# A change to a kernel

A Trainium2 kernel in raw Bass. Each change is traced through the code before it is run; then its result is given, and at the end why.

## The inputs

The reference program's inputs, by name, type and shape:

~~~text
x: float32 [6250, 256]
src: int32 [206250]
dst: int32 [206250]
edge_attr_3: float32 [206250, 3]
L0_gnn_W: float32 [256, 256]
L0_gnn_a_src: float32 [8, 32]
L0_gnn_a_dst: float32 [8, 32]
L0_gnn_edge_W: float32 [256, 3]
L0_gnn_edge_b: float32 [256]
L0_gnn_bias: float32 [256]
L0_mix_W_qkv: float32 [256, 384]
L0_mix_W_out: float32 [128, 256]
L0_mix_b_out: float32 [256]
L0_ffn_Wr: float32 [256, 8]
L0_ffn_br: float32 [8]
L0_ffn_W1: float32 [8, 256, 512]
L0_ffn_b1: float32 [8, 512]
L0_ffn_W2: float32 [8, 512, 256]
L0_ffn_b2: float32 [8, 256]
L0_ffn_gamma: float32 [256]
L0_ffn_beta: float32 [256]
~~~

## The kernel

This version passes the check below. Parts that the changes do not touch are left out, as marked.

~~~python
from contextlib import ExitStack
import math
import concourse.bass as bass
from concourse import mybir
F32 = mybir.dt.float32
BF16 = mybir.dt.bfloat16
I32 = mybir.dt.int32
ALU = mybir.AluOpType
ACT = mybir.ActivationFunctionType
AX = mybir.AxisListType
N, D = 6250, 256
E = 206250
H, DH = 8, 32
T = 125
NT = N // T
ET = E // T
K = 128
KC = D // K
HB = DH + 1
HD = H * HB
HR = HD + H
SR = HD + H
J = 15
GE = J * T
G = E // GE
# ... lines 26 to 32 stand in the diff
EK = 32
NP = 3
QK = 128
# ... lines 36 to 40 left out
CH = 2 * T
NCH = N // CH
LOADS = 10
# ... lines 44 to 49 stand in the diff
              L0_ffn_br, L0_ffn_W1, L0_ffn_b1, L0_ffn_W2, L0_ffn_b2, L0_ffn_gamma, L0_ffn_beta, out):
    assert N % T == 0 and E % GE == 0 and NT % 2 == 0 and NCH % 2 == 1 and G % 2 == 0 and W <= 2 * T
    node_table = nc.dram_tensor("node_table", (N, HR), F32, kind="Internal").ap()
    state_table = nc.dram_tensor("state_table", (N + 2 * T, SR), F32, kind="Internal").ap()
    window_table = nc.dram_tensor("window_table", (N + 2 * T, NP * HD), BF16, kind="Internal").ap()
    with ExitStack() as ctx:
        ctx.enter_context(nc.allow_non_contiguous_dma(reason="weights of a few hundred elements"))
        def sb(name, shape, dt=F32):
            return ctx.enter_context(nc.sbuf_tensor(name, shape, dt))
        def sem(name):
            return ctx.enter_context(nc.semaphore(name))
        X = sb("X", [T, NT, D])
        xnT = sb("xnT", [K, KC, N])
        lent = xnT[:, :, :].rearrange("p k n -> p (k n)")
# ... lines 64 to 66 left out
        def later(rows, shape, pattern, **sizes):
            nonlocal taken
            size = int(math.prod(shape))
            taken += size
            assert taken <= NT * 2 * QK
            return shared[0:rows, taken - size:taken].rearrange(pattern, **sizes)
        early = sb("early", [K, 4168])
        early_taken = 0
        def place(rows, shape, dt=F32, pattern=None, **sizes):
            nonlocal early_taken
            words = -(-int(math.prod(shape)) * (2 if dt == BF16 else 4) // 4)
            early_taken += words
            assert early_taken <= 4168
            view = early[0:rows, early_taken - words:early_taken]
            view = view if dt == F32 else view.bitcast(dt)
            return view.rearrange(pattern, **sizes) if pattern else view
        ident = sb("ident", [K, K])
# ... lines 84 to 135 left out
        same, apart, before = (later(T, [T], "p f -> p f") for _ in range(3))
# ... lines 137 to 147 left out
        to_i = sb("to_i", [T, 1], I32)
        taken = 0
# ... lines 150 to 156 stand in the diff
        nat_ok = sb("nat_ok", [G, 1])
        nat_loc = sb("nat_loc", [G, 1])
        nat_str = sb("nat_str", [G, 1])
        base_i = sb("base_i", [1, G], I32)
        straddle = sb("straddle", [1, G + 1])
        ok = sb("ok", [1, 2])
        ok_i = sb("ok_i", [1, 1], I32)
        last_hot = sb("last_hot", [W, G])
        iota_p = sb("iota_p", [W, 1])
        C = G * J
# ... lines 167 to 174 stand in the diff
        M = later(T, [2, J, W], "p (b j w) -> p b j w", b=2, j=J)
        MT_mem = sb("MT_mem", [W, 2 * J * T + 10], BF16)
        zpad = MT_mem[0:T, 0:NP * HD]
        init_row = MT_mem[0:T, NP * HD:NP * HD + 2 * SR].bitcast(F32)
        MT = MT_mem[:, 0:2 * J * T].rearrange("p (b j e) -> p b j e", b=2, j=J)
        nat_f = MT_mem[0:G, 0:2 * (GE + 2)].bitcast(F32)
        iota_w = sb("iota_w", [T, W])
        e0 = sb("e0", [1, W])
        src_g = sb("src_g", [T, 2, J], I32)
# ... lines 184 to 210 stand in the diff
        crow = sb("crow", [1, HD])
        taken = 0
        W1 = later(K, [TOP, KC, FF], "p (n k f) -> p n k f", n=TOP, k=KC)
        W2 = later(K, [TOP, FC, D], "p (n c f) -> p n c f", n=TOP, c=FC)
        hid = later(K, [2, TOP * FC, CH], "p (b j e) -> p b j e", b=2, j=TOP * FC)
        agg = later(T, [2, D], "p (b f) -> p b f", b=2)
        b2 = later(1, [TOP, D], "p (b f) -> p b f", b=TOP)
# ... lines 218 to 239 left out
        bank = [ctx.enter_context(nc.psum_tensor(f"bank{i}", [K, 512], F32)) for i in range(8)]
# ... lines 241 to 245 left out
        s_const = sem("s_const")
# ... lines 247 to 255 left out
        s_xnT = sem("s_xnT")
        s_xnTs = sem("s_xnTs")
        s_xnTr = sem("s_xnTr")
        s_rows = sem("s_rows")
# ... lines 260 to 267 left out
        s_ctx = sem("s_ctx")
# ... lines 269 to 271 left out
        s_mix = sem("s_mix")
        s_mixed = sem("s_mixed")
        s_passed = sem("s_passed")
# ... lines 275 to 287 left out
        g_done = sem("g_done")
        f_nat = [sem(f"f_nat{i}") for i in range(4)]
        f_natd = sem("f_natd")
# ... lines 291 to 293 left out
        f_ok = sem("f_ok")
        f_pad = sem("f_pad")
        f_wst = [sem(f"f_wst{i}") for i in range(2)]
        s_wp = sem("s_wp")
        s_wv = sem("s_wv")
# ... lines 299 to 305 stand in the diff
        f_ET = sem("f_ET")
        f_eaT = sem("f_eaT")
# ... lines 308 to 311 left out
        f_hd = sem("f_hd")
        f_relu = sem("f_relu")
# ... lines 314 to 326 stand in the diff
        f_C5 = sem("f_C5")
        f_craw = sem("f_craw")
# ... lines 329 to 332 left out
        s_x1 = sem("s_x1")
        s_yr = sem("s_yr")
        s_yT = sem("s_yT")
# ... lines 336 to 343 left out
        s_l2 = sem("s_l2")
        s_yrow, s_z = sem("s_yrow"), sem("s_z")
        s_zst, s_zmv, s_zvar, s_zsd, s_zr = (sem(n) for n in ("s_zst", "s_zmv", "s_zvar", "s_zsd", "s_zr"))
        s_n1, s_n2, s_n3, s_res = (sem(n) for n in ("s_n1", "s_n2", "s_n3", "s_res"))
# ... lines 348 to 364 stand in the diff
        COLUMNS_ACT = [n for n in range(len(column_batches)) if n not in COLUMNS_VEC]
        COLV, COLA = len(COLUMNS_VEC), len(COLUMNS_ACT)
        column_read = [(f_colv, COLUMNS_VEC.index(n) + 1) if n in COLUMNS_VEC else (f_cola, COLUMNS_ACT.index(n) + 1)
# ... lines 368 to 374 stand in the diff
            weight_loads = [
                (Wg[:, :, :], L0_gnn_W.rearrange("(k p) i -> p k i", p=K)),
# ... lines 377 to 379 left out
                (Wenc0[3:4, :], L0_gnn_edge_b.unsqueeze(0)),
# ... lines 381 to 478 left out
        def _(po):
# ... lines 480 to 492 left out
            po.memset(zrow[:, :], 0.0).then_inc(s_const, 1)
            po.iota(spare[:, :], pattern=[[0, 1]], base=N, channel_multiplier=1,
                    allow_small_or_imprecise_dtypes=True).then_inc(s_const, 1)
            po.iota(iota_p[:, :], pattern=[[0, 1]], base=0, channel_multiplier=1,
                    allow_small_or_imprecise_dtypes=True).then_inc(s_const, 1)
            po.iota(iota_w[:, :], pattern=[[1, W]], base=0, channel_multiplier=0,
                    allow_small_or_imprecise_dtypes=True).then_inc(s_const, 1)
            po.memset(identb[:, :], 0.0).then_inc(s_const, 1)
            po.memset(WencP[:, :], 0.0).then_inc(s_const, 1)
            po.memset(ew_parts[:, :, :, :], 0.0).then_inc(s_const, 1)
# ... lines 503 to 514 stand in the diff
            po.affine_select(out=ident[:, :], in_=ident[:, :], compare_op=ALU.not_equal, fill=1.0,
                             base=0, pattern=[[-1, K]], channel_multiplier=1).then_inc(s_const, 1)
            po.affine_select(out=identb[:, :], in_=identb[:, :], compare_op=ALU.not_equal, fill=1.0,
                             base=0, pattern=[[-1, K]], channel_multiplier=1).then_inc(s_const, 1)
            po.memset(e0[:, 0:1], 1.0).then_inc(s_const, 1)
            po.memset(es[:, 0:J, 18:21], 1.0).then_inc(s_const, 1)
            po.affine_select(out=lower[:, :], in_=lower[:, :], compare_op=ALU.is_gt, fill=0.0,
                             base=0, pattern=[[-1, T]], channel_multiplier=1).then_inc(s_const, 1)
            po.affine_select(out=tri8[:, :, :], in_=tri8[:, :, :], compare_op=ALU.is_gt, fill=0.0,
                             base=0, pattern=[[1, X8], [-1, X8]], channel_multiplier=0).then_inc(s_const, 1)
# ... lines 525 to 581 left out
            def in_groups():
                def gathers(g, par, piece):
                    po.wait_ge(f_agg, VN * g + piece + 1)
                    po.sem_inc(s_passed, 1)
                    for j in range(VT * piece, VT * piece + VT):
                        po.indirect_dma_start(out=Gr[:, par, j, :], out_offset=None, in_=node_table,
                                              in_offset=bass.IndirectOffsetOnAxis(ap=src_g[:, par, j:j + 1], axis=0)
                                              ).then_inc(f_G[par], 16)
                def attributes(g):
# ... lines 591 to 596 left out
                    po.sem_inc(s_passed, 1)
                    po.tensor_tensor(es_res[:, :, :], ea_g, es[:, 0:J, 0:3], ALU.subtract).then_inc(f_esp, 1)
                    po.wait_ge(f_esp, 5 * g + 2)
                    po.sem_inc(s_passed, 1)
                    po.tensor_copy(es[:, 0:J, 6:9], es_res[:, :, :]).then_inc(f_esp, 1)
                    po.wait_ge(f_esp, 5 * g + 3)
                    po.sem_inc(s_passed, 1)
                    po.tensor_tensor(es_res[:, :, :], es_res[:, :, :], es[:, 0:J, 6:9], ALU.subtract).then_inc(f_esp, 1)
                    po.wait_ge(f_esp, 5 * g + 4)
                    po.sem_inc(s_passed, 1)
# ... lines 607 to 630 stand in the diff
                    group(2 * i + 1, 1)
                group(G - 2, 0)
                group(G - 1, 1, last=True)
            po.wait_ge(f_colv, COLV)
            po.wait_ge(f_cola, COLA)
            po.wait_ge(f_ok, 4)
            grouped = po.value_load(ok_i[0:1, 0:1], min_val=0, max_val=1)
            with po.If(grouped == 1):
                in_groups()
            with po.Else():
# ... lines 641 to 647 stand in the diff
            for ki in range(KC):
                for kh in range(KC):
                    mm = pe.transpose(bank[ki][:, kh * K:(kh + 1) * K], Wg[:, kh, ki * K:(ki + 1) * K], ident[:, :])
                mm.then_inc(s_setup_pe, 1)
            for ki in range(KC):
                for kh in range(KC):
                    mm = pe.matmul(bank[2 + ki][:, 0:2 * H], Wg[:, kh, ki * K:(ki + 1) * K], a_blocks[:, kh, :],
                                   start=(kh == 0), stop=(kh == KC - 1))
                mm.then_inc(s_setup_pe, 1)
            for ki in range(KC):
                mm = pe.transpose(bank[4][:, ki * K:(ki + 1) * K], Wqkv[:, ki, 0:QK], ident[:, :])
            mm.then_inc(s_setup_pe, 1)
            pe.wait_ge(s_ewp, 15)
            for k in range(KC):
                mm = pe.transpose(bank[5][:, k * K // 2:(k + 1) * K // 2].bitcast(BF16),
# ... lines 663 to 665 left out
            def turn(t, par):
                pe.wait_ge(s_xn, t + 1)
                pe.wait_ge(s_xnTs, t + 1)
                for k in range(KC):
                    mm = pe.transpose(bank[par][:, k * T:(k + 1) * T], xn[:, par, k * K:(k + 1) * K], ident[0:T, 0:T])
                mm.then_inc(s_xnT, 1)
            def node_rows(t, par):
# ... lines 673 to 678 left out
                for k in range(KC):
                    mm = pe.matmul(bank[4 + par][0:T, 0:2 * QK], xnTs[:, par, k, :], Wqkv[:, k, QK:3 * QK],
# ... lines 681 to 740 left out
            for n, (kind, dest, sources, scale) in enumerate(column_batches):
# ... lines 742 to 744 left out
                for k, source in enumerate(sources):
                    mm = pe.transpose(bank[n % 4][0:T, k * G:(k + 1) * G], source, idg)
# ... lines 747 to 749 left out
            def any_order():
                with pe.Fori(0, ET) as t:
# ... lines 752 to 759 left out
                    for b in range(2):
                        mm = pe.matmul(bank[3 + b][0:T, 0:4 * T], ones[0:T, 0:T],
                                       spread[:, 4 * b:4 * b + 4, :].rearrange("p h e -> p (h e)"), start=True, stop=True)
                    mm.then_inc(g_p, 1)
# ... lines 764 to 766 left out
            def in_groups():
                enc, spread_h, mt, sums, small, turned = bank[0:2], bank[2:4], bank[4], bank[5], bank[6], bank[7]
                def turn_attributes(g, n):
                    pe.wait_ge(f_es, 4 * g + 4)
                    pe.wait_ge(f_eaT, g + 1)
                    pe.wait_ge(f_craw, g + 1)
# ... lines 773 to 779 stand in the diff
                    pe.wait_ge(f_MT, BN * gx + b + 1)
                    for k in range(BT):
                        mm = pe.transpose(mt[:, k * T:(k + 1) * T], M[:, px, BT * b + k, :], ident[0:T, 0:T])
                    mm.then_inc(f_MTp, 1)
                def tile(gx, px, kx, j):
                    if j == 0:
                        pe.wait_ge(f_eaT, gx + 2)
                        pe.wait_ge(f_win[px], 16 * kx + 16)
# ... lines 788 to 791 left out
                    pe.matmul(enc[n][0:T, 0:HD], eaTg[EK * q:EK * (q + 1), px, j // EQ, :],
                              WencP[EK * q:EK * (q + 1), :], start=True, stop=True).then_inc(f_enc, 1)
                    pe.wait_ge(f_prod, J * gx + j + 1)
                    for part in range(NP):
                        mm = pe.matmul(spread_h[n][0:T, 0:HD], MT[:, px, j, :], win[:, px, part, :],
                                       start=(part == 0), stop=(part == NP - 1))
# ... lines 798 to 824 stand in the diff
                        pe.wait_ge(f_P, gy + 1)
                    for j in range(VT * piece, VT * piece + VT):
                        mm = pe.matmul(sums[:, 0:HD], M[:, py, j, :], Gr[:, py, j, 0:HD], start=(j == 0), stop=False)
                    if piece == VN - 1:
# ... lines 829 to 864 stand in the diff
                    step(2 * i + 1, 1, i, 2 * i, 0, i)
                    step(2 * i + 2, 0, i + 1, 2 * i + 1, 1, i)
                step(G - 1, 1, G // 2 - 1, G - 2, 0, G // 2 - 1, last=True)
                step(None, None, None, G - 1, 1, G // 2 - 1)
            pe.wait_ge(f_ok, 4)
# ... lines 870 to 874 left out
            with pe.Fori(0, NT // 2) as i:
                for par in range(2):
# ... lines 877 to 879 left out
                    for k in range(KC):
                        mm = pe.transpose(bank[par][:, k * T:(k + 1) * T], xn[:, par, k * K:(k + 1) * K], ident[0:T, 0:T])
                    mm.then_inc(s_yT, 1)
            pe.wait_ge(s_ysum, 1)
            for k in range(KC):
                mm = pe.matmul(bank[2][0:1, 0:X8], ysum[:, k:k + 1], Wr[:, k, :], start=(k == 0), stop=(k == KC - 1))
# ... lines 886 to 891 left out
            def hidden(c, cp):
                for j in range(TOP * FC):
                    n, f = j // FC, j % FC
                    pe.wait_ge(s_hid, TOP * FC * c + j + 1)
                    for k in range(KC):
                        mm = pe.matmul(bank[j % 4][:, 0:CH], W1[:, n, k, f * K:(f + 1) * K],
# ... lines 898 to 917 left out
        def _(ac):
# ... lines 919 to 947 left out
            with ac.Fori(0, NT // 10) as i:
                ac.wait_ge(s_kshift, i + 1)
                for j in range(10):
                    t = 10 * i + j
                    ac.wait_ge(s_ctx, t + 1)
                    ac.activation(kexp[:, j % 2, :], KV[:, bass.ds(t, 1), 0:QK].rearrange("p a f -> p (a f)"),
                                  ACT.Exp).then_inc(s_kexp, 1)
            def any_order():
                with ac.Fori(0, ET) as t:
                    ac.wait_ge(g_v, v_done("shift", t))
                    ac.activation(ew[:, :], shifted[:, :], ACT.Exp).then_inc(g_ew, 1)
            def in_groups():
                enc, mt, sums, turned = bank[0:2], bank[4], bank[5], bank[7]
                def attributes(g):
                    ac.wait_ge(f_ET, g + 1)
                    par = attributes.par
# ... lines 964 to 970 stand in the diff
                                  mt[:, 0:BT * T].rearrange("p (k e) -> p k e", k=BT), ACT.Copy).then_inc(f_MT, 1)
                def encode(gx, px, j):
                    n = (px + j) % 2
                    ac.wait_ge(f_enc, J * gx + j + 1)
                    ac.wait_ge(f_prod, J * gx + j + 1)
                    ac.activation(er[:, n, :], enc[n][0:T, 0:HD], ACT.Relu).then_inc(f_relu, 1)
                def step(gx, px, kx, gy, py, ky, last=False):
                    if gx is not None:
                        onehot(gx, px, 0)
                        onehot(gx, px, 1)
                    for j in range(J):
                        if gx is not None:
# ... lines 983 to 993 stand in the diff
                        if gx is not None and j == 10 and not last:
# ... lines 995 to 1001 stand in the diff
                attributes(0)
                step(0, 0, 0, None, None, None)
# ... lines 1004 to 1006 left out
                step(G - 1, 1, G // 2 - 1, G - 2, 0, G // 2 - 1, last=True)
# ... lines 1008 to 1047 left out
                    roots(2 * i + cp)
            roots(NCH - 1)
# ... lines 1050 to 1056 stand in the diff
                ve.sem_inc(s_passed, 1)
                for j in range(PER_LOAD):
                    ve.bn_stats(stats[:, j, :], X[:, bass.ds(PER_LOAD * part + j, 1), :]
                                .rearrange("p a f -> p (a f)")).then_inc(s_stats, 1)
                ve.wait_ge(s_stats, PER_LOAD * (n + 1))
                ve.sem_inc(s_passed, 1)
# ... lines 1063 to 1238 left out
            def in_groups():
                spread_h, small, turned = bank[2:4], bank[6], bank[7]
# ... lines 1241 to 1246 left out
                def product(gx, px, j):
# ... lines 1248 to 1250 left out
                    ve.wait_ge(f_red, J * gx + j + 1)
                    ve.tensor_tensor(pr[:, n, :], er[:, n, :], spread_h[n][0:T, 0:HD], ALU.mult).then_inc(f_prod, 1)
                def add_up(gx, px, j):
                    n = (px + j) % 2
                    ve.wait_ge(f_prod, J * gx + j + 3)
                    ve.tensor_reduce(al[:, px, j, :], pr[:, n, :].rearrange("p (h b) -> p h b", h=H), AX.X,
                                     ALU.add).then_inc(f_red, 1)
                def scores(gy, py, ky):
                    ve.wait_ge(f_red, J * gy + J + 2)
# ... lines 1260 to 1312 stand in the diff
                    ve.tensor_tensor(rows[:, :, :, 0:DH], rows[:, :, :, 0:DH],
                                     rows[:, :, :, DH:HB].broadcast_to([T, VT, H, DH]), ALU.mult).then_inc(f_v, 1)
                def carried(gy):
                    ve.wait_ge(f_fac, gy + 1)
# ... lines 1317 to 1359 stand in the diff
                    step(2 * i + 2, 0, i + 1, 2 * i + 1, 1, i)
                step(G - 1, 1, G // 2 - 1, G - 2, 0, G // 2 - 1, last=True)
                step(None, None, None, G - 1, 1, G // 2 - 1)
            steps = 0
            def did(ins, s=f_natd):
                nonlocal steps
                ins.then_inc(s, 1)
                steps += 1
                ve.wait_ge(s, steps)
# ... lines 1369 to 1374 left out
            did(ve.tensor_copy(nat_f[:, 1:GE + 1], nat_dst[:, :].bitcast(I32)))
            did(ve.tensor_copy(nat_nextf[:, :], nat_next[:, :]))
            did(ve.tensor_tensor(nat_dst[:, 0:GE - 1], nat_f[:, 2:GE + 1], nat_f[:, 1:GE], ALU.subtract))
            did(ve.tensor_reduce(nat_gap[:, 0:1], nat_dst[:, 0:GE - 1], AX.X, ALU.min))
            did(ve.tensor_tensor(nat_gap[:, 1:2], nat_nextf[:, :], nat_f[:, GE:GE + 1], ALU.subtract))
            did(ve.tensor_tensor(nat_str[:, :], nat_nextf[:, :], nat_f[:, GE:GE + 1], ALU.is_equal))
            did(ve.tensor_tensor(nat_loc[:, :], nat_f[:, GE:GE + 1], nat_f[:, 1:2], ALU.subtract))
# ... lines 1382 to 1389 stand in the diff
            ve.wait_ge(f_rows, 1)
            ve.tensor_reduce(ok[:, 0:1], bank[6][0:1, 0:G], AX.X, ALU.min).then_inc(f_natd, 1)
            ve.wait_ge(f_natd, NAT_STEPS + 1)
# ... lines 1393 to 1398 stand in the diff
                ve.wait_ge(f_turn, n + 1)
                kind, dest, _, scale = column_batches[n]
                ve.tensor_scalar(dest, bank[n % 4][0:T, 0:G * dest.shape[1]].rearrange("p (j g) -> p j g", g=G),
                                 scale, None, ALU.mult).then_inc(f_colv, 1)
            ve.wait_ge(f_cola, COLA)
            ve.wait_ge(f_colv, COLV)
            ve.wait_ge(f_ok, 4)
# ... lines 1406 to 1467 left out
                done(ve.tensor_scalar(r["first"][:, :], r["rank"][:, :], float(n), None, ALU.is_equal))
# ... lines 1469 to 1541 left out
~~~

## The check

Each version is built for the chip and then run in the instruction-level simulator with its race detector on. The run must end, and the outputs must be finite and agree with the reference within bounds. A version can fail by a data race, a semaphore race, a deadlock, NaN or inf, wrong values, a read of memory that it has not written, or a refusal by the build. The simulator fills memory that was never written with NaN and refuses most reads of bytes that still belong to an earlier tile. The race detector takes semaphore waits and drains, with what follows from them, as order. Queue order serves between TensorE's matmuls and transposes, except in the row-tile case below; on another engine it does not order a compute instruction's write after an earlier compute instruction's read, whatever the distance. It also counts as data races, when nothing orders them, two engines on one PSUM bank and 32-partition quadrant, reads included; two matmuls from different row tiles of one tiling mode into one bank and quadrant; and two Pool instructions in which different Q7 cores both read or both write the same 16 partitions, the cores being counted from each operand's start partition. A wait on an engine's compute instruction covers its earlier compute instructions. Most reads of SBUF or PSUM bytes last written under another tensor's name are refused, padding included.

## Change 1, to the kernel above

~~~diff
--- before.py
+++ after.py
@@ -26,7 +26,7 @@
 W = 128
 BT = 3
 BN = J // BT
-VT = 5
+VT = 3
 VN = J // VT
 EQ = 4
 EB = (J + EQ - 1) // EQ
@@ -44,6 +44,8 @@
 PER_LOAD = NT // LOADS
 EPS = 1e-5
 LOW = -3.0e38
+BREAK = -1.0e38
+JR = J + 1
 CAPACITY = float(math.ceil(N * 1.25 / X8))
 def gps_block(nc, x, src, dst, edge_attr_3, L0_gnn_W, L0_gnn_a_src, L0_gnn_a_dst, L0_gnn_edge_W,
               L0_gnn_edge_b, L0_gnn_bias, L0_mix_W_qkv, L0_mix_W_out, L0_mix_b_out, L0_ffn_Wr,
@@ -150,7 +152,7 @@
         nat_src = later(G, [GE], "p f -> p f")
         nat_dst = later(G, [GE], "p f -> p f")
         nat_ea = later(G, [3 * GE], "p f -> p f")
-        nat_new = later(G, [GE + 1], "p f -> p f")
+        nat_new = later(G, [GE], "p f -> p f")
         nat_next = sb("nat_next", [G, 1], I32)
         nat_nextf = sb("nat_nextf", [G, 1])
         nat_gap = sb("nat_gap", [G, 4])
@@ -167,8 +169,14 @@
         col_src = lent[0:T, 0:C].bitcast(I32)
         col_loc = lent[0:T, C:2 * C]
         col_new = lent[0:T, 2 * C:3 * C]
-        col_last = lent[0:T, 3 * C:4 * C]
+        rows_at = 3 * C
+        any_new = lent[0:1, rows_at:rows_at + H * JR + 1]
+        end_row = lent[0:1, rows_at + 256:rows_at + 256 + H * JR]
+        head_row = lent[0:1, rows_at + 512:rows_at + 512 + H * JR]
+        into_f = lent[0:1, rows_at + 768:rows_at + 768 + H * JR]
+        into_b = lent[0:1, rows_at + 1024:rows_at + 1024 + H * JR + 1]
         col_ea = lent[0:T, 4 * C:7 * C]
+        assert 1024 + H * JR < C and H * JR == K
         taken = 0
         early_taken = 0
         Gr = later(T, [2, J, HR], "p (b j f) -> p b j f", b=2, j=J)
@@ -184,27 +192,25 @@
         win = place(W, [2, NP, HD], BF16, "p (b n f) -> p b n f", b=2, n=NP)
         es = sb("es", [T, EB * EQ, EK], BF16)
         es_res = sb("es_res", [T, J, 3])
-        penB = sb("penB", [T, J, H])
+        penB = sb("penB", [T, H, JR])
         eaTg = place(K, [2, EB, T], BF16, "p (b q e) -> p b q e", b=2, q=EB)
-        penT = place(J * H, [2, T], F32, "p (b e) -> p b e", b=2)
+        penT = place(K, [2, T + 1], F32, "p (b e) -> p b e", b=2)
         er = place(T, [2, HD], F32, "p (b f) -> p b f", b=2)
         pr = place(T, [2, HD], F32, "p (b f) -> p b f", b=2)
         al = place(T, [2, J, H], F32, "p (b j h) -> p b j h", b=2, j=J)
         alx = place(T, [J, H], F32, "p (j h) -> p j h", j=J)
-        alL = place(T, [J, H], F32, "p (j h) -> p j h", j=J)
-        Fs = place(J * H, [T])
-        Fm = sb("Fm", [T, 2, J, H + 1])
-        cmr = sb("cmr", [1, H + 1])
-        pres = sb("pres", [W, J + 1])
-        wmx = place(W, [J + 1, H], F32, "p (j h) -> p j h", h=H)
-        mW = sb("mW", [W, H])
-        mWr = sb("mWr", [W, H])
-        mWp = sb("mWp", [W, H, NP], BF16)
-        mE = place(T, [J * H])
+        alL = place(T, [H, JR], F32, "p (h k) -> p h k", h=H)
+        by_tile = alL.rearrange("p h k -> p k h")[:, 0:J, :]
+        run_f = place(K, [T])
+        run_b = place(K, [T])
+        ends = sb("ends", [K, 2])
+        into = sb("into", [K, 2])
+        c_old = sb("c_old", [1, H])
+        part_from = sb("part_from", [1, G + 1])
         dsh = place(T, [J * H])
         hot = sb("hot", [W, 2])
         Ps = place(W, [2, HD], F32, "p (b f) -> p b f", b=2)
-        c_raw = sb("c_raw", [1, SR])
+        c_raw = sb("c_raw", [1, HD])
         c_dif = sb("c_dif", [1, H])
         c_fac = sb("c_fac", [1, H])
         c_fs = sb("c_fs", [1, H])
@@ -299,7 +305,6 @@
         f_es = sem("f_es")
         f_esp = sem("f_esp")
         f_src = sem("f_src")
-        f_last = sem("f_last")
         f_hot = sem("f_hot")
         f_G = [sem(f"f_G{i}") for i in range(2)]
         f_win = [sem(f"f_win{i}") for i in range(2)]
@@ -314,13 +319,17 @@
         f_prod = sem("f_prod")
         f_red = sem("f_red")
         f_al0, f_al = sem("f_al0"), sem("f_al")
-        f_C1, f_scan, f_C2, f_Fm = sem("f_C1"), sem("f_scan"), sem("f_C2"), sem("f_Fm")
-        f_cm = sem("f_cm")
+        f_C1 = sem("f_C1")
+        f_C2 = sem("f_C2")
         f_C3 = sem("f_C3")
+        f_C4 = sem("f_C4")
         f_w = sem("f_w")
-        f_C4 = sem("f_C4")
-        f_mE, f_dsh, f_exp = sem("f_mE"), sem("f_dsh"), sem("f_exp")
-        f_dif, f_fac, f_fs, f_crow = sem("f_dif"), sem("f_fac"), sem("f_fs"), sem("f_crow")
+        MAX_STEPS = ("old least lead fwd bwd head breaks endrow headrow across_f across_b first dif clamp "
+                     "into again_f again_b both shift").split()
+        def w_done(name, g):
+            return len(MAX_STEPS) * g + len(MAX_STEPS) + MAX_STEPS.index(name) + 1
+        f_exp = sem("f_exp")
+        f_fac, f_fs, f_crow = sem("f_fac"), sem("f_fs"), sem("f_crow")
         f_v = sem("f_v")
         f_agg = sem("f_agg")
         f_P = sem("f_P")
@@ -348,17 +357,18 @@
         s_out = [sem(f"s_out{i}") for i in range(2)]
         f_eaTb = sem("f_eaTb")
         NAT_STEPS = 15
+        MESSAGES_AT, SUM_AT = (6, 8, 10, 12, 13), (8, 10, 12, 13, 14)
+        START = 9
         column_batches = []
         def batches(kind, dest, sources, scale=1.0):
             for a in range(0, len(sources), 4):
                 part = sources[a:a + 4]
                 column_batches.append((kind, dest[:, a:a + len(part), :], part, scale))
-        def tiles_of(nat, at=0):
-            return [nat[:, j * T + at:(j + 1) * T + at] for j in range(J)]
+        def tiles_of(nat):
+            return [nat[:, j * T:(j + 1) * T] for j in range(J)]
         batches("src", col_src.rearrange("p (g j) -> p j g", j=J), tiles_of(nat_src))
         batches("loc", col_loc.rearrange("p (g j) -> p j g", j=J), tiles_of(nat_dst))
-        batches("new", col_new.rearrange("p (g j) -> p j g", j=J), tiles_of(nat_new), LOW)
-        batches("last", col_last.rearrange("p (g j) -> p j g", j=J), tiles_of(nat_new, 1))
+        batches("new", col_new.rearrange("p (g j) -> p j g", j=J), tiles_of(nat_new), BREAK)
         batches("ea", col_ea.rearrange("p (g m) -> p m g", m=3 * J),
                 [nat_ea[:, 3 * T * j + c:3 * T * (j + 1):3] for j in range(J) for c in range(3)])
         COLUMNS_VEC = [n for n, b in enumerate(column_batches) if b[0] == "src" or n % 2]
@@ -368,7 +378,7 @@
                        for n in range(len(column_batches))]
         block = ctx.enter_context(nc.Block())
         WEIGHT_LOADS = 15
-        CONSTS = 35
+        CONSTS = 34
         @block.sync
         def _(sp):
             x_tiles = x.rearrange("(t p) f -> p t f", p=T)
@@ -503,12 +513,11 @@
             po.memset(zpad[:, :], 0.0).then_inc(s_const, 1)
             po.memset(e0[:, :], 0.0).then_inc(s_const, 1)
             po.memset(es[:, :, :], 0.0).then_inc(s_const, 1)
-            po.memset(c_raw[:, :], 0.0).then_inc(s_const, 1)
             po.memset(straddle[:, :], 0.0).then_inc(s_const, 1)
             po.memset(nat_next[:, :], N).then_inc(s_const, 1)
             po.iota(r["num"][:, :], pattern=[[1, X8]], base=0, channel_multiplier=0,
                     allow_small_or_imprecise_dtypes=True).then_inc(s_const, 1)
-            n = 21
+            n = 20
             po.wait_ge(s_init, 1)
             po.memset(init_row[:, HD:SR], LOW).then_inc(s_init, 1)
             po.wait_ge(s_const, n)
@@ -607,24 +616,27 @@
                     po.tensor_copy(es[:, 0:J, 12:15], es_res[:, :, :]).then_inc(f_esp, 1)
                     for at, of in ((3, 0), (9, 0), (15, 6)):
                         po.tensor_copy(es[:, 0:J, at:at + 3], es[:, 0:J, of:of + 3]).then_inc(f_es, 1)
-                    po.tensor_copy(penB[:, :, :], col_new[:, bass.ds(J * g, J)].unsqueeze(2)
-                                   .broadcast_to([T, J, H])).then_inc(f_es, 1)
+                    po.tensor_copy(penB[:, :, 0:J], col_new[:, bass.ds(J * g, J)].unsqueeze(1)
+                                   .broadcast_to([T, H, J])).then_inc(f_es, 1)
                 zero = 0
                 def group(g, par, last=False):
                     po.wait_ge(f_agg, VN * g + 1)
                     po.sem_inc(s_passed, 1)
                     po.tensor_copy(src_g[:, par, :], col_src[:, bass.ds(J * g, J)]).then_inc(f_src, 1)
-                    po.tensor_copy(Fm[:, par, :, H:H + 1], col_last[:, bass.ds(J * g, J)].unsqueeze(2)
-                                   ).then_inc(f_last, 1)
                     po.wait_ge(f_src, g + 1)
                     gathers(g, par, 0)
                     if not last:
                         attributes(g + 1)
-                    gathers(g, par, 1)
-                    gathers(g, par, 2)
+                    for piece in range(1, VN):
+                        gathers(g, par, piece)
                     po.wait_ge(f_craw, g + 2)
                     po.sem_inc(s_passed, 1)
                     po.tensor_copy(hot[:, par:par + 1], last_hot[:, bass.ds(g, 1)]).then_inc(f_hot, 1)
+                for buffer, value in ((hot[:, 1:2], 0.0), (Ps[:, 1, :], 0.0), (into_f, 0.0),
+                                      (into_b, 0.0), (any_new, BREAK), (penB[:, :, :], BREAK), (alL[:, :, :], 0.0),
+                                      (penT[:, 0, T:T + 1], 0.0), (penT[:, 1, T:T + 1], 0.0)):
+                    po.memset(buffer, value).then_inc(f_hot, 1)
+                po.wait_ge(f_hot, START)
                 attributes(zero)
                 with po.Fori(0, G // 2 - 1) as i:
                     group(2 * i, 0)
@@ -641,7 +653,7 @@
                 any_order()
         @block.tensor
         def _(pe):
-            for s, credit in ((s_xnT, 2), (s_rows, 2), (s_ctx, 2), (s_mix, 2), (s_yT, 2), (s_l2, 4), (f_hd, 2 * J), (f_agg, 6)):
+            for s, credit in ((s_xnT, 2), (s_rows, 2), (s_ctx, 2), (s_mix, 2), (s_yT, 2), (s_l2, 4), (f_hd, 2 * J), (f_agg, 2 * VN)):
                 pe.sem_inc(s, credit)
             pe.wait_ge(s_const, CONSTS)
             pe.wait_ge(s_wload, WEIGHT_LOADS * 16)
@@ -773,7 +785,7 @@
                     for b in range(EB):
                         pe.transpose(turned[:, 64 * b:64 * b + 64].bitcast(BF16)[:, 0:T],
                                      es[:, EQ * b:EQ * b + EQ, :].rearrange("p j r -> p (j r)"), identb[0:T, 0:T])
-                    pe.transpose(turned[0:J * H, 256:256 + T], penB[:, :, :].rearrange("p j h -> p (j h)"),
+                    pe.transpose(turned[:, 256:256 + T], penB[:, :, :].rearrange("p h k -> p (h k)"),
                                  ident[0:T, 0:T]).then_inc(f_ET, 1)
                 def turn_onehot(gx, px, b):
                     pe.wait_ge(f_M, BN * gx + b + 1)
@@ -798,27 +810,22 @@
                     mm.then_inc(f_hd, 1)
                 def scores_to_rows(gy):
                     pe.wait_ge(f_al, gy + 1)
-                    pe.wait_ge(f_mE, gy + 1)
-                    pe.transpose(small[0:J * H, 0:T], alL[:, :, :].rearrange("p j h -> p (j h)"),
-                                 ident[0:T, 0:T]).then_inc(f_C1, 1)
-                def maxima_to_columns(gy):
-                    pe.wait_ge(f_scan, gy + 1)
-                    pe.transpose(small[0:T, 0:J * H], Fs[:, :], ident[0:J * H, 0:J * H]).then_inc(f_C2, 1)
-                def maxima_by_window_row(gy, py):
-                    pe.wait_ge(f_Fm, gy + 1)
-                    pe.wait_ge(f_last, gy + 1)
-                    pe.wait_ge(f_cm, 2 * gy + 2)
-                    for j in range(J):
-                        pe.matmul(small[:, (H + 1) * j:(H + 1) * (j + 1)], M[:, py, j, :], Fm[:, py, j, :],
-                                  start=True, stop=True)
-                    pe.matmul(small[:, (H + 1) * J:(H + 1) * (J + 1)], e0[:, :], cmr[:, :],
-                              start=True, stop=True).then_inc(f_C3, 1)
-                def maxima_to_edges(gy, py):
-                    pe.wait_ge(f_w, 8 * gy + 8)
-                    for j in range(J):
-                        mm = pe.matmul(small[0:T, H * NP * j:H * NP * (j + 1)], MT[:, py, j, :],
-                                       mWp[:, :, :].rearrange("p h n -> p (h n)"), start=True, stop=True)
-                    mm.then_inc(f_C4, 1)
+                    pe.wait_ge(f_w, w_done("shift", gy) - len(MAX_STEPS))
+                    pe.transpose(small[:, 0:T], alL[:, :, :].rearrange("p h k -> p (h k)"), ident[0:T, 0:T])
+                    pe.wait_ge(f_w, w_done("least", gy))
+                    pe.transpose(small[0:1, 384:384 + K], ends[:, 1:2], ident[:, :]).then_inc(f_C1, 1)
+                def ends_to_row(gy):
+                    pe.wait_ge(f_w, w_done("head", gy))
+                    pe.transpose(small[0:1, 128:128 + K], run_f[:, T - 1:T], ident[:, :])
+                    pe.transpose(small[0:1, 256:256 + K], ends[:, 0:1], ident[:, :]).then_inc(f_C2, 1)
+                def into_to_columns(gy):
+                    pe.wait_ge(f_w, w_done("across_b", gy))
+                    for n, row in enumerate((into_f, into_b[:, 1:K + 1])):
+                        mm = pe.transpose(small[:, 126 + n:127 + n], row, ident[0:1, 0:1])
+                    mm.then_inc(f_C3, 1)
+                def maxima_to_edges(gy):
+                    pe.wait_ge(f_w, w_done("both", gy))
+                    pe.transpose(small[0:T, 0:K], run_f[:, :], ident[:, :]).then_inc(f_C4, 1)
                 def add_messages(gy, py, piece):
                     pe.wait_ge(f_v, VN * gy + piece + 1)
                     if piece == 0:
@@ -829,36 +836,35 @@
                         pe.wait_ge(f_crow, gy + 1)
                         mm = pe.matmul(sums[:, 0:HD], e0[:, :], crow[:, :], start=False, stop=True)
                     mm.then_inc(f_agg, 1)
-                def last_node(gy, py, turned_read):
-                    pe.wait_ge(f_P, gy + 2)
-                    pe.wait_ge(f_hot, gy + 1)
-                    pe.wait_ge(f_eaT, turned_read)
-                    pe.matmul(turned[0:1, 0:HD], hot[:, py:py + 1], Ps[:, py, :], start=True, stop=True)
-                    pe.matmul(turned[0:1, HD:SR], hot[:, py:py + 1], mW[:, :], start=True, stop=True).then_inc(f_C5, 1)
+                def last_node_before(gy, py):
+                    pe.wait_ge(f_P, gy + 1)
+                    pe.wait_ge(f_hot, gy + START)
+                    pe.wait_ge(f_eaT, gy + 2)
+                    pe.matmul(turned[0:1, 0:HD], hot[:, 1 - py:2 - py], Ps[:, 1 - py, :],
+                              start=True, stop=True).then_inc(f_C5, 1)
                 def step(gx, px, kx, gy, py, ky, last=False):
-                    if gx is not None:
-                        turn_onehot(gx, px, 0)
                     if gy is not None:
                         scores_to_rows(gy)
                     if gx is not None:
+                        turn_onehot(gx, px, 0)
                         turn_onehot(gx, px, 1)
                     for j in range(J):
                         if gx is not None:
                             tile(gx, px, kx, j)
+                        if gy is not None and j == 1:
+                            ends_to_row(gy)
                         if gy is not None and j == 2:
-                            maxima_to_columns(gy)
+                            into_to_columns(gy)
                         if gx is not None and j in (2, 5, 8):
                             turn_onehot(gx, px, j // 3 + 2)
                         if gy is not None and j == 4:
-                            maxima_by_window_row(gy, py)
+                            maxima_to_edges(gy)
                         if gy is not None and j == 6:
-                            maxima_to_edges(gy, py)
+                            last_node_before(gy, py)
                         if gx is not None and j == 10 and not last:
                             turn_attributes(gx + 1, gx + 2)
-                        if gy is not None and j in (10, 12, 14):
-                            add_messages(gy, py, (j - 10) // 2)
-                    if gy is not None:
-                        last_node(gy, py, G + 1 if last or gx is None else gy + 4)
+                        if gy is not None and j in SUM_AT:
+                            add_messages(gy, py, SUM_AT.index(j))
                 turn_attributes(0, 1)
                 step(0, 0, 0, None, None, None)
                 with pe.Fori(0, G // 2 - 1) as i:
@@ -964,7 +970,7 @@
                     ac.activation(eaTg[:, par, :, :],
                                   turned[:, 0:64 * EB].bitcast(BF16).rearrange("p (b e) -> p b e", b=EB)[:, :, 0:T],
                                   ACT.Copy).then_inc(f_eaTb, 1)
-                    ac.activation(penT[:, par, :], turned[0:J * H, 256:256 + T], ACT.Copy).then_inc(f_eaT, 1)
+                    ac.activation(penT[:, par, 0:T], turned[:, 256:256 + T], ACT.Copy).then_inc(f_eaT, 1)
                 def onehot(gx, px, b):
                     ac.wait_ge(f_MTp, BN * gx + b + 1)
                     ac.activation(MT[:, px, BT * b:BT * (b + 1), :],
@@ -983,11 +989,11 @@
                             encode(gx, px, j)
                         if gx is not None and j in (2, 5, 8):
                             onehot(gx, px, j // 3 + 2)
+                        if gy is not None and j == 4:
+                            ac.wait_ge(f_w, w_done("clamp", gy))
+                            ac.activation(c_fac[:, :], c_dif[:, :], ACT.Exp).then_inc(f_fac, 1)
                         if gy is not None and j == 6:
-                            ac.wait_ge(f_dif, 2 * gy + 2)
-                            ac.activation(c_fac[:, :], c_dif[:, :], ACT.Exp).then_inc(f_fac, 1)
-                        if gy is not None and j == 8:
-                            ac.wait_ge(f_dsh, gy + 1)
+                            ac.wait_ge(f_w, w_done("shift", gy))
                             ac.activation(Gr[:, py, :, 0:HD].rearrange("p j (h b) -> p j h b", h=H)[:, :, :, DH:HB],
                                           dsh[:, :].rearrange("p (j h) -> p j h", h=H).unsqueeze(3),
                                           ACT.Exp).then_inc(f_exp, 1)
@@ -995,7 +1001,7 @@
                             attributes.par = 1 - px
                             attributes(gx + 1)
                     if gy is not None:
-                        ac.wait_ge(f_agg, VN * gy + VN + 6)
+                        ac.wait_ge(f_agg, VN * gy + 3 * VN)
                         ac.wait_ge(f_stored, gy + 1)
                         ac.activation(Ps[:, py, :], sums[:, 0:HD], ACT.Copy).then_inc(f_P, 1)
                 attributes.par = 0
@@ -1050,7 +1056,7 @@
         @block.vector
         def _(ve):
             ve.memset(kmax[:, :], LOW).then_inc(s_kmax, 2)
-            for s, credit in ((s_mixed, 2), (s_x1, 2), (s_z, 4), (g_done, 1), (s_wv, 8), (f_prod, 2), (f_red, 2), (f_mE, 1), (f_craw, 3)):
+            for s, credit in ((s_mixed, 2), (s_x1, 2), (s_z, 4), (g_done, 1), (s_wv, 8), (f_prod, 2), (f_red, 2), (f_w, len(MAX_STEPS)), (f_craw, 2)):
                 ve.sem_inc(s, credit)
             def part_stats(part, n):
                 ve.wait_ge(s_mv, n)
@@ -1260,53 +1266,57 @@
                     ve.wait_ge(f_G[py], 16 * J * ky + 16 * J)
                     ve.tensor_tensor(alx[:, :, :], al[:, py, :, :], Gr[:, py, :, HD:HR], ALU.add).then_inc(f_al0, 1)
                     ve.wait_ge(f_al0, gy + 1)
-                    ve.scalar_tensor_tensor(out=alL[:, :, :], in0=alx[:, :, :], scalar=0.2, in1=alx[:, :, :],
+                    ve.scalar_tensor_tensor(out=by_tile, in0=alx[:, :, :], scalar=0.2, in1=alx[:, :, :],
                                             op0=ALU.mult, op1=ALU.max).then_inc(f_al, 1)
+                def w(ins):
+                    ins.then_inc(f_w, 1)
+                def before_scores(gy, py):
+                    heads = end_row.rearrange("p (h k) -> p h k", k=JR)
+                    w(ve.tensor_copy(c_old[:, :].unsqueeze(2), into_f.rearrange("p (h k) -> p h k", k=JR)[:, :, J:JR]))
+                    w(ve.tensor_reduce(ends[:, 1:2], penT[:, py, 0:T], AX.X, ALU.min))
+                    ve.wait_ge(f_w, w_done("old", gy))
+                    w(ve.tensor_scalar(heads[:, :, 0:1], c_old[:, :].unsqueeze(2), part_from[0:1, bass.ds(gy, 1)],
+                                       None, ALU.add))
                 def running_maxima(gy, py):
                     ve.wait_ge(f_C1, gy + 1)
-                    ve.tensor_tensor_scan(Fs[:, :], penT[:, py, :], small[0:J * H, 0:T], LOW, ALU.add,
-                                          ALU.max).then_inc(f_scan, 1)
-                def keep_last(gy, py):
+                    w(ve.tensor_tensor_scan(run_f[:, :], penT[:, py, 0:T], small[:, 0:T], BREAK, ALU.add, ALU.max))
+                    w(ve.tensor_tensor_scan(run_b[:, ::-1], penT[:, py, T:0:-1], small[:, 0:T][:, ::-1], BREAK,
+                                            ALU.add, ALU.max))
+                    ve.wait_ge(f_w, w_done("bwd", gy))
+                    w(ve.tensor_tensor(ends[:, 0:1], run_b[:, 0:1], penT[:, py, 0:1], ALU.add))
+                    w(ve.tensor_copy(any_new[:, 1:K + 1], small[0:1, 384:384 + K]))
+                def maxima_over_tiles(gy):
                     ve.wait_ge(f_C2, gy + 1)
-                    ve.wait_ge(f_last, gy + 1)
-                    ve.tensor_tensor(Fm[:, py, :, 0:H], small[0:T, 0:J * H].rearrange("p (j h) -> p j h", h=H),
-                                     Fm[:, py, :, H:H + 1].broadcast_to([T, J, H]), ALU.mult).then_inc(f_Fm, 1)
-                    went_on = straddle[0:1, bass.ds(gy, 1)]
-                    ve.wait_ge(f_craw, gy + 3)
-                    ve.tensor_scalar(cmr[:, 0:H], c_raw[:, HD:SR], went_on, None, ALU.mult).then_inc(f_cm, 1)
-                    ve.tensor_copy(cmr[:, H:H + 1], went_on).then_inc(f_cm, 1)
-                def window_maxima(gy):
-                    by_tile = small[:, 0:(H + 1) * (J + 1)].rearrange("p (j c) -> p j c", c=H + 1)
+                    w(ve.tensor_copy(end_row.rearrange("p (h k) -> p h k", k=JR)[:, :, 1:JR],
+                                     small[0:1, 128:128 + K].rearrange("p (h k) -> p h k", k=JR)[:, :, 0:J]))
+                    w(ve.tensor_copy(head_row, small[0:1, 256:256 + K]))
+                    ve.wait_ge(f_w, w_done("endrow", gy))
+                    w(ve.tensor_tensor_scan(into_f, any_new[:, 0:K], end_row, BREAK, ALU.add, ALU.max))
+                    ve.wait_ge(f_w, w_done("headrow", gy))
+                    w(ve.tensor_tensor_scan(into_b[:, 0:K][:, ::-1], any_new[:, K:0:-1], head_row[:, ::-1], BREAK,
+                                            ALU.add, ALU.max))
+                    ve.wait_ge(f_w, w_done("across_b", gy))
+                    w(ve.tensor_tensor(c_dif[:, :].unsqueeze(2), end_row.rearrange("p (h k) -> p h k", k=JR)[:, :, 0:1],
+                                       into_b[:, 0:K].rearrange("p (h k) -> p h k", k=JR)[:, :, 0:1], ALU.max))
+                    ve.wait_ge(f_w, w_done("first", gy))
+                    w(ve.tensor_tensor(c_dif[:, :], c_old[:, :], c_dif[:, :], ALU.subtract))
+                    ve.wait_ge(f_w, w_done("dif", gy))
+                    w(ve.tensor_scalar(c_dif[:, :], c_dif[:, :], 0.0, None, ALU.min))
+                def node_maxima(gy, py):
                     ve.wait_ge(f_C3, gy + 1)
-                    ve.tensor_scalar(pres[:, :].unsqueeze(2), by_tile[:, :, H:H + 1], 1.0, -LOW, ALU.subtract,
-                                     ALU.mult).then_inc(f_w, 1)
-                    ve.wait_ge(f_w, 8 * gy + 1)
-                    ve.tensor_tensor(wmx[:, :, :], by_tile[:, :, 0:H], pres[:, :].unsqueeze(2)
-                                     .broadcast_to([W, J + 1, H]), ALU.add).then_inc(f_w, 1)
-                    ve.wait_ge(f_w, 8 * gy + 2)
-                    ve.tensor_reduce(mW[:, :], wmx[:, :, :].rearrange("p j h -> p h j"), AX.X, ALU.max).then_inc(f_w, 1)
-                    ve.wait_ge(f_w, 8 * gy + 3)
-                    ve.tensor_copy(mWp[:, :, 0:1], mW[:, :].unsqueeze(2)).then_inc(f_w, 1)
-                    ve.tensor_tensor(c_dif[:, :], c_raw[:, HD:SR], mW[0:1, :], ALU.subtract).then_inc(f_dif, 1)
-                    ve.wait_ge(f_w, 8 * gy + 4)
-                    ve.tensor_tensor(mWr[:, :].unsqueeze(2), mW[:, :].unsqueeze(2), mWp[:, :, 0:1],
-                                     ALU.subtract).then_inc(f_w, 1)
-                    ve.wait_ge(f_w, 8 * gy + 5)
-                    ve.tensor_copy(mWp[:, :, 1:2], mWr[:, :].unsqueeze(2)).then_inc(f_w, 1)
-                    ve.wait_ge(f_dif, 2 * gy + 1)
-                    ve.tensor_scalar(c_dif[:, :], c_dif[:, :], 0.0, None, ALU.min).then_inc(f_dif, 1)
-                    ve.wait_ge(f_w, 8 * gy + 6)
-                    ve.tensor_tensor(mWr[:, :].unsqueeze(2), mWr[:, :].unsqueeze(2), mWp[:, :, 1:2],
-                                     ALU.subtract).then_inc(f_w, 1)
-                    ve.wait_ge(f_w, 8 * gy + 7)
-                    ve.tensor_copy(mWp[:, :, 2:3], mWr[:, :].unsqueeze(2)).then_inc(f_w, 1)
+                    w(ve.tensor_copy(into[:, :], small[:, 126:128]))
+                    ve.wait_ge(f_w, w_done("into", gy))
+                    w(ve.tensor_tensor_scan(run_f[:, :], penT[:, py, 0:T], small[:, 0:T], into[:, 0:1],
+                                            ALU.add, ALU.max))
+                    w(ve.tensor_tensor_scan(run_b[:, ::-1], penT[:, py, T:0:-1], small[:, 0:T][:, ::-1],
+                                            into[:, 1:2], ALU.add, ALU.max))
+                    ve.wait_ge(f_w, w_done("again_b", gy))
+                    w(ve.tensor_tensor(run_f[:, :], run_f[:, :], run_b[:, :], ALU.max))
                 def shift(gy):
                     ve.wait_ge(f_C4, gy + 1)
-                    ve.tensor_reduce(mE[:, :], small[0:T, 0:J * H * NP].rearrange("p (m n) -> p m n", n=NP), AX.X,
-                                     ALU.add).then_inc(f_mE, 1)
-                    ve.wait_ge(f_mE, gy + 2)
-                    ve.tensor_tensor(dsh[:, :], alL[:, :, :].rearrange("p j h -> p (j h)"), mE[:, :],
-                                     ALU.subtract).then_inc(f_dsh, 1)
+                    w(ve.tensor_tensor(dsh[:, :].rearrange("p (j h) -> p j h", h=H), by_tile,
+                                       small[0:T, 0:K].rearrange("p (h k) -> p k h", h=H)[:, 0:J, :],
+                                       ALU.subtract))
                 def messages(gy, py, piece):
                     ve.wait_ge(f_exp, gy + 1)
                     rows = Gr[:, py, VT * piece:VT * (piece + 1), 0:HD].rearrange("p j (h b) -> p j h b", h=H)
@@ -1317,43 +1327,46 @@
                     ve.tensor_scalar(c_fs[:, :], c_fac[:, :], straddle[0:1, bass.ds(gy, 1)], None,
                                      ALU.mult).then_inc(f_fs, 1)
                     ve.wait_ge(f_fs, gy + 1)
-                    ve.wait_ge(f_agg, VN * gy + 6)
+                    ve.wait_ge(f_craw, gy + 3)
+                    ve.wait_ge(f_agg, VN * gy + 2 * VN)
                     ve.tensor_tensor(crow[:, :].rearrange("p (h b) -> p h b", h=H),
                                      c_raw[:, 0:HD].rearrange("p (h b) -> p h b", h=H),
                                      c_fs[:, :].unsqueeze(2).broadcast_to([1, H, HB]), ALU.mult).then_inc(f_crow, 1)
-                def last_node(gy):
+                def last_node_before(gy):
                     ve.wait_ge(f_C5, gy + 1)
-                    ve.wait_ge(f_crow, gy + 1)
-                    ve.tensor_copy(c_raw[:, :], turned[0:1, 0:SR]).then_inc(f_craw, 1)
+                    ve.tensor_copy(c_raw[:, :], turned[0:1, 0:HD]).then_inc(f_craw, 1)
                 def step(gx, px, kx, gy, py, ky, last=False):
+                    if gy is not None:
+                        scores(gy, py, ky)
+                        before_scores(gy, py)
                     if gx is not None:
                         onehot(gx, px, 0)
                         onehot(gx, px, 1)
                     if gy is not None:
-                        scores(gy, py, ky)
+                        running_maxima(gy, py)
                     for j in range(J):
                         if gx is not None:
                             product(gx, px, j)
                             if j:
                                 add_up(gx, px, j - 1)
+                        if gy is not None and j == 1:
+                            maxima_over_tiles(gy)
                         if gx is not None and j in (0, 3, 6):
                             onehot(gx, px, j // 3 + 2)
-                        if gy is not None and j == 1:
-                            running_maxima(gy, py)
                         if gy is not None and j == 3:
-                            keep_last(gy, py)
+                            node_maxima(gy, py)
                         if gy is not None and j == 5:
-                            window_maxima(gy)
-                        if gy is not None and j == 7:
                             shift(gy)
-                        if gy is not None and j in (9, 11, 13):
-                            messages(gy, py, (j - 9) // 2)
-                        if gy is not None and j == 13:
+                        if gy is not None and j in MESSAGES_AT:
+                            messages(gy, py, MESSAGES_AT.index(j))
+                        if gy is not None and j == 9:
+                            last_node_before(gy)
+                        if gy is not None and j == 11:
                             carried(gy)
                     if gx is not None:
                         add_up(gx, px, J - 1)
-                    if gy is not None:
-                        last_node(gy)
+                ve.wait_ge(f_hot, START)
+                ve.wait_ge(f_natd, NAT_STEPS + 2)
                 step(0, 0, 0, None, None, None)
                 with ve.Fori(0, G // 2 - 1) as i:
                     step(2 * i + 1, 1, i, 2 * i, 0, i)
@@ -1382,8 +1395,8 @@
             did(ve.tensor_scalar(nat_gap[:, 2:3], nat_loc[:, :], -1.0, float(W - 1), ALU.mult, ALU.add))
             did(ve.tensor_reduce(nat_ok[:, :], nat_gap[:, 0:3], AX.X, ALU.min))
             did(ve.tensor_scalar(nat_dst[:, :], nat_f[:, 1:GE + 1], nat_f[:, 1:2], None, ALU.subtract))
-            did(ve.tensor_tensor(nat_new[:, :], nat_f[:, 1:GE + 2], nat_f[:, 0:GE + 1], ALU.not_equal))
-            did(ve.memset(nat_new[:, 0:GE + 1:T], 1.0))
+            did(ve.tensor_tensor(nat_new[:, :], nat_f[:, 1:GE + 1], nat_f[:, 0:GE], ALU.not_equal))
+            did(ve.memset(nat_new[:, 0:1], 0.0))
             ve.wait_ge(f_nat[2], 16)
             did(ve.tensor_copy(nat_src[:, :], nat_src[:, :].bitcast(I32)))
             assert steps == NAT_STEPS
@@ -1393,6 +1406,9 @@
             ve.tensor_scalar(ok_i[:, :], ok[:, 0:1], 0.0, None, ALU.is_ge).then_inc(f_ok, 1)
             ve.tensor_copy(base_i[:, :], bank[6][0:1, 128:128 + G]).then_inc(f_ok, 1)
             ve.tensor_copy(straddle[:, 1:G + 1], bank[6][0:1, 256:256 + G]).then_inc(f_ok, 1)
+            ve.wait_ge(f_ok, 3)
+            ve.tensor_scalar(part_from[:, :], straddle[:, :], 1.0, -BREAK, ALU.subtract,
+                             ALU.mult).then_inc(f_natd, 1)
             ve.tensor_scalar(last_hot[:, :], bank[6][:, 384:384 + G], iota_p[:, :], None,
                              ALU.is_equal).then_inc(f_ok, 1)
             for n in COLUMNS_VEC:
~~~

### Trace

1. Hunks in order.
 - VT 5→3, so VN = 5. BREAK = -1e38 and JR = 16 are added.
 - nat_new shrinks to GE columns; col_last becomes row views of `lent` (any_new, end_row, head_row, into_f, into_b).
 - penB is [T,8,16], penT [128,2,126], alL [T,8,16]; run_f, run_b, ends, into, c_old, part_from are new; Fs, Fm, cmr, pres, wmx, mW and mE go.
 - Semaphores: f_w carries 18 named steps with an initial credit of 18; f_last, f_scan, f_Fm, f_cm, f_mE, f_dsh, f_dif go.
 - CONSTS 35→34 and n 21→20.
 - Pool: group loop, START memsets. TensorE: f_agg credit 2·VN = 10, new transposes, hot × Ps moved. ScalarE: exp waits. VectorE: all maxima steps, f_craw credit 2, part_from.

2. Counts. One s_const memset (c_raw) goes, so 35→34 and 21→20 agree. G = 206250/1875 = 110, C = 1650, H·JR = 128 = K, and 1024+128 = 1152 < 1650. The rows end at 3C+1024+129, below 4C, so col_ea is untouched.

3. Space in `early` (4168 words). Visible changes: penT 250→252, alL 120→128, Fs 125 removed, run_f+run_b 250 added, wmx 128 and mE 120 removed. The total falls by 113 words. `later` also falls by one word, and the new sb tensors are small.

4. MAX_STEPS order against issue order: old, least, lead (before_scores), fwd, bwd, head, breaks (running_maxima), endrow, headrow, across_f, across_b, first, dif, clamp (maxima_over_tiles), into, again_f, again_b, both (node_maxima), shift. Counting these gives 7 + 7 + 4 + 1 = 19. The split string is old, least, lead, fwd, bwd, head, breaks, endrow, headrow (9), across_f, across_b, first, dif, clamp (14), into, again_f, again_b, both, shift (19). So the 18 of step 1 is wrong; it is 19, and `len(MAX_STEPS)` is used throughout, so the credit and issues agree. w_done("old",0) = 0+19+0+1 = 20, which is the credit plus the first increment.

5. Are f_w waits unambiguous, given that all increments come from VectorE? They arrive in that engine's FIFO order, and a wait on an engine's compute instruction covers its earlier compute instructions. The TensorE wait `w_done("shift", gy) - len(MAX_STEPS)` for gy = 0 is 19, met by the credit, and for gy = 1 it is 38, the shift of group 0.

6. First reads of the buffers.
 - into_f is zeroed by Pool, so c_old for gy = 0 is 0; the J slots are read by `old`. `ve.wait_ge(f_hot, START)`: nine memsets (hot, Ps, into_f, into_b, any_new, penB, alL, penT twice) equal START 9.
 - into_b[:,128] is a zero that the transposed view 1:129 reads. any_new[0] stays BREAK. penB column J is BREAK.
 - end_row: lead writes slot k=0 of each head, and endrow writes 1:16. Every slot is written each group.
 - run_f rows of pad k=15: alL is 0 there and penT is BREAK, so they are finite.

7. Could the Pool memsets race with earlier users of their places? `early` and `lent` held setup weights and xnT; Pool reaches in_groups after `po.wait_ge(f_colv, COLV)`, `f_cola` and f_ok ≥ 4. Those waits already stood before the old writes to penB and Fm. The rows lie in the former col_last span of lent, formerly written by ScalarE or VectorE after the same xnT use. Pool's memsets follow column writes, whose own ordering against the xnT readers lies in lines left out. VectorE column writes at 4C onward do not overlap.
 hot, memset column 1, is later written by tensor_copy on the same Pool engine: group(1) writes hot[:,1] after f_craw ≥ 3, hence after last_node_before(0), which waited f_hot ≥ START.
 Memset starts on the same core partitions: into_f, into_b and any_new start at partition 0, with disjoint bytes. Could two Pool instructions on the same 16 partitions race between different cores? All operands start at partition 0, so cores match.

8. penT column T is memset by Pool and penT[:, par, 0:T] is written by ScalarE, so they are disjoint. PE attributes wait f_es, which follows the memset of penB on Pool after `po.wait_ge(f_hot, START)`. VectorE reads column T after its START wait.
 alL: Pool memset, then VectorE by_tile after START.

9. Reverse slices. `penT[:, py, T:0:-1]` has 125 columns T..1, `run_b[:, ::-1]` runs 124..0, `any_new[:, K:0:-1]` has 128. For e=124 the penalty is penT[T] = 0, so run_b[124] = max(initial, x). For e, penalty new[e+1] breaks between e and e+1. This is correct. The first scan uses BREAK; BREAK+0 gives x. Two penalties give -2e38 and the max with x stops growth, so no overflow. part_from = (straddle-1)·1e38: straddle 1 gives 0, 0 gives -1e38.

10. Across tiles. any_new[i+1] = minimum of pen over tile row i: BREAK if any break. Index: into_f[i] = max(any_new[i]+into_f[i-1], end_row[i]). With end_row slot k = end of tile k-1 and any_new[i] = that of row i-1, into_f[k] is the maximum entering tile k. At k = 0, any_new[i] is row 15 of the previous head, BREAK by padding. penT of row 0 column 0 is 0 (`did(ve.memset(nat_new[:, 0:1], 0.0))`), so the carried maximum enters through part_from. Slot k=15 is the maximum leaving the group, c_old for the next.
 into_b reversed: into_b[i] = max(any_new[i+1]+into_b[i+1], head_row[i]); head_row[i] = run_b[0]+pen[0]. For row 15 any_new is BREAK and head_row is about BREAK. Row i's backward initial is into_b[i+1], the view `into_b[:,1:K+1]`. For row 14 it is into_b[15], about -1e38. head_row of row 15: run_b[0] is max(…)=0 there because alL pads are 0, so 0+BREAK. Row 127 takes the zero at into_b[128], a harmless pad.

11. c_dif = max(end_row slot 0, into_b slot 0): the maximum of the first node including the carry. For gy = 0 straddle is 0, so lead is 0-1e38, and c_dif is 0 minus a finite score, clamped; c_fs = c_fac·0 = 0. For c_old at a node whose start is in the previous group, into_f at k=15 is only its running maximum up to the group end. Was the sum in Ps for the last node scaled by the same maximum? Within the group all its edges got that maximum, because the backward scan covers the group. This agrees.

12. PSUM bank 6 (`small`): PE writes and VectorE reads must be ordered. Scores transpose after f_al and the last shift. ends_to_row waits head; but `breaks` on VectorE reads small[0:1,384:512] after head. Does PE's ends_to_row, waiting only for w_done("head"), run beside `breaks`? the wait asks for 19g+19+6, and `w(ve.tensor_copy(any_new[:, 1:K + 1], small[0:1, 384:384 + K]))` is the seventh step, 19g+19+7. It starts only after f_C1, so PE's own signal comes before it, but nothing in the head wait covers its read.

13. Does another PE wait before ends_to_row cover it? In a middle step, tile j=1 waits `f_prod` for J·gx+2; with the credit of 2 that names only the previous group's products, while product(gx,0) sits behind `breaks` on VectorE. f_M for onehot 1 is issued before running_maxima. Lines 788–791 are left out and might hold more. The final `step(None, None, None, G - 1, 1, G // 2 - 1)` settles it: no tile or turn_onehot runs, so PE goes from scores_to_rows straight to `pe.wait_ge(f_w, w_done("head", gy))` and its two transposes into small[0:1,128:384]. VectorE's `breaks` reads the same bank 6, quadrant 0. The columns differ, but the Trainium skill's PSUM page says the collision is by bank and quadrant, not by address. Nothing orders that pair.

14. Remaining bank 6 pairs. into_to_columns waits across_b, past endrow and headrow; maxima_to_edges waits both, past again_b and into; scores waits the previous shift. Those are ordered.

15. Carry and messages. PE last_node_before(gy) at j=6 waits f_P ≥ gy+1, so with its unseen initial credit it needs Ps of gy-1. VectorE overwrites c_raw only after its own carried of the prior group; its read-after-write uses `ve.wait_ge(f_craw, gy + 3)` with credit 2. The write after carried's read follows f_C5 from a PE matmul whose f_P wait depends on the previous sums and so on f_crow. Messages at 6, 8, 10, 12, 13 precede sums at 8, 10, 12, 13, 14; carried at j=11 precedes the final piece. No cycle appears.

16. Weighing. The arithmetic of the new scans holds and the counts agree. One unordered pair stands: ends_to_row writing bank 6 while `breaks` may still read it, one f_w step short. It is open in every build because the wait value names the earlier instruction. The forecast is a data race on a PSUM bank.

Verdict before the run: it fails with a data race (chance of passing: 6 in 100).

### Result

The version failed with a data race.

~~~text
PsumBankConflict: PSUM bank conflict (core 0): PE WRITE(bank6) and the earlier DVE READ(bank6) both use PSUM bank 6, partitions 0-31, and nothing orders them: the earlier instruction is DVE instruction #635 and engine PE is only synchronized with DVE instructions through #634.
Prior Instruction I-3989 : DVE TensorCopy out=[dt.float32@xnT_set+4951:[[12500, 1], [1, 128]]] in=[dt.float32@bank6_set+384:[[512, 1], [1, 128]]]  update:S[f_w]++1
Current Instruction I-1590 :  PE Matmult wait:S[f_w]>=R[PE_tmp_1587] out=[dt.float32@bank6_set+128:[[512, 1], [1, 128]]] in=[dt.float32@ident_set:[[128, 128], [1, 128]], dt.float32@early_set+3212:[[4168, 128], [1, 1]]] start_tensor_calc=True stop_tensor_calc=True is_transpose=True tile_size=(128, 32) tile_position=(0, 0) 
~~~

## Trying a fix

Steps 12 to 14 found it: the earlier DVE READ, instruction #635 (`I-3989`), is `breaks`, reading bank6+384. PE `I-1590` writes bank6+128 in `ends_to_row`, synchronized only through #634, which is `head`. The wait has to name `breaks`, the last bank 6 reader there.

~~~diff
--- before.py
+++ after.py
@@ -816,5 +816,5 @@
                     pe.transpose(small[0:1, 384:384 + K], ends[:, 1:2], ident[:, :]).then_inc(f_C1, 1)
                 def ends_to_row(gy):
-                    pe.wait_ge(f_w, w_done("head", gy))
+                    pe.wait_ge(f_w, w_done("breaks", gy))
                     pe.transpose(small[0:1, 128:128 + K], run_f[:, T - 1:T], ident[:, :])
                     pe.transpose(small[0:1, 256:256 + K], ends[:, 0:1], ident[:, :]).then_inc(f_C2, 1)
~~~

The wait rises by one `f_w` step and covers the copy into `any_new` as well as `head`. No cycle arises: `breaks` needs only `f_C1`, which TensorE signals before this wait, and VectorE asks for `f_C2` only afterwards. Counts and space stay as they were. The other bank 6 waits, `across_b`, `both` and `shift`, already follow their readers. The remaining risk is a later fault in lines left out or in the new scans. Chance of passing: 84 in 100.

The patched version passed the check.

The pass confirms that the missing order was the one between `breaks` and `ends_to_row`. It does not prove each left-out wait by itself, and the patched version was not run on a chip. The patch cures the fault: both transposes now start after the read, one `f_w` step later. It takes back no part of the change.

## Why change 1 failed

The rule is the one in the Trainium skill's PSUM page: a TensorE write and a VectorE read are kept apart by bank and quadrant, not by column. Before the change, `maxima_to_columns` waited `f_scan`, whose step was then the last bank 6 read issued before it.

A run on a chip could go wrong (not run): that page says such an overlap raises `PSUM_COLLISION` and mostly corrupts the read.

The trace in hindsight. The forecast was right. Step 12 decided it by comparing the sixth and seventh `f_w` steps, and step 13 confirmed it. One count was false: step 1's "18 named steps" and "initial credit of 18"; `MAX_STEPS` holds 19 names, as step 4 corrected. These counts hold: 20 for `old`, 19 and 38 for the scores wait, 113 words saved, nine memsets for `START`.

Step 13 left the loop open because lines 788–791 are left out, and argued from the final `step`. The message's wait value is a register, so the reported pair is likely in the loop, where those lines do not cover it. Steps 7 and 15 rest on left-out lines (the xnT readers, the `f_P` credit); the pass of the patched version raises no complaint there.

To carry over. When a change adds accesses by two engines to one PSUM bank, check that every two of them from different engines on the same 32-partition quadrant are ordered, directly or through other waits, even in other columns and even when both read. A wait for the step that makes the input may stop short of a later read of that bank.
